# A change to a kernel

A Trainium2 kernel in raw Bass. Each change is traced through the code before it is run; then its result is given, and at the end why.

## The inputs

From the reference program:

~~~python
kernel_name = 'mk_decoder_postln_d2_seqx_r8_3a3897'
~~~

The reference program's inputs, by name, type and shape:

~~~text
x: float32 [32, 128, 128]
ctx_1024: float32 [32, 77, 128]
mask_Bx1x1xS2_if1: int32 [32, 1, 1, 77]
L0_attn_w_q: float32 [16, 64, 128]
L0_attn_w_k: float32 [16, 64, 128]
L0_attn_w_v: float32 [16, 64, 128]
L0_attn_w_o: float32 [128, 1024]
L0_xattn_Wq: float32 [128, 128]
L0_xattn_bq: float32 [128]
L0_xattn_Wk: float32 [128, 128]
L0_xattn_bk: float32 [128]
L0_xattn_Wv: float32 [128, 128]
L0_xattn_bv: float32 [128]
L0_xattn_Wo: float32 [128, 128]
L0_xattn_bo: float32 [128]
L0_xattn_w1: float32 [64, 3]
L0_xattn_b1: float32 [64]
L0_xattn_w2: float32 [64, 64]
L0_xattn_b2: float32 [64]
L0_xattn_w3: float32 [1, 64]
L0_xattn_b3: float32 [1]
L0_ffn_router_w: float32 [8, 128]
L0_ffn_expert_weights: float32 [8, 128, 128]
L1_attn_in_proj_w: float32 [512, 128]
L1_attn_conv_w: float32 [256, 1, 4]
L1_attn_conv_b: float32 [256]
L1_attn_x_proj_w: float32 [96, 256]
L1_attn_dt_proj_w: float32 [256, 64]
L1_attn_dt_proj_b: float32 [256]
L1_attn_A_log: float32 [256, 16]
L1_attn_D: float32 [256]
L1_attn_out_proj_w: float32 [128, 256]
L1_xattn_Wv: float32 [8, 8]
L1_xattn_Wk: float32 [8, 8]
L1_xattn_Wq: float32 [8, 8]
L1_xattn_Wo: float32 [128, 128]
L1_xattn_bo: float32 [128]
L1_ffn_gate_w: float32 [8, 128]
L1_ffn_w1: float32 [8, 128, 128]
L1_ffn_b1: float32 [8, 128]
L1_ffn_w2: float32 [8, 128, 128]
L1_ffn_b2: float32 [8, 128]
L1_ffn_w3: float32 [8, 128, 128]
L1_ffn_b3: float32 [8, 128]
L1_ffn_sw1: float32 [256, 128]
L1_ffn_sw2: float32 [256, 128]
L1_ffn_sw3: float32 [128, 256]
~~~

## The kernel

This version passes the check below. Parts that the changes do not touch are left out, as marked.

~~~python
from contextlib import ExitStack
import concourse.bass as bass
from concourse import mybir
F32 = mybir.dt.float32
BF16 = mybir.dt.bfloat16
I32 = mybir.dt.int32
ALU = mybir.AluOpType
ACT = mybir.ActivationFunctionType
X = mybir.AxisListType.X
P = 128
B = 32
G = 4
NG = B // G
W = G * P
SC = 77
EPS = 1e-5
AH, AD = 16, 64
XH, XD = 16, 8
E = 8
DI, NS, DR, KC = 256, 16, 64, 4
LOG_T_MIN, LOG_T_MAX = -2.302585092994046, 2.302585092994046
def stage_memory(nc, memory):
    return lambda name, shape, dtype=F32: memory.enter_context(nc.sbuf_tensor(name, shape, dtype))
# ... lines 24 to 52 left out
        last = dve.tensor_scalar(c.ys[:, j, :], c.resid[:, j, :], c.meanvar[:, j, 0:1], c.rstd[:, j:j + 1],
                                 ALU.subtract, ALU.mult)
# ... lines 55 to 58 left out
def tail_pool(c, pool, n, shifts=False):
    pool.wait_ge(c.var_done, n + 1)
    last = pool.tensor_tensor(c.rstd[:, :], c.var_eps[:, :], c.w["minus_half"][:, :], ALU.pow)
    if shifts:
        pool.drain()
        last = pool.tensor_tensor(c.shift[:, :], c.minus_mean[:, :], c.rstd[:, :], ALU.mult)
    last.then_inc(c.rstd_done, 1)
# ... lines 66 to 71 left out
        last = act.activation(c.ys[:, j, :], c.resid[:, j, :], ACT.Identity, scale=c.rstd[:, j:j + 1],
                              bias=c.shift[:, j:j + 1])
    last.then_inc(c.y_normed, 1)
def tail_pe(c, pe, n, bank):
    if c.last:
        return
    pe.wait_ge(c.y_normed, n + 1)
    for j in range(G):
        last = pe.transpose(bank[:, j * P:(j + 1) * P], c.ys[:, j, :], c.w["ident"][:, :])
    last.then_inc(c.y_transposed, 1)
def tail_act(c, act, n, bank):
    if c.last:
        return
    act.wait_ge(c.y_transposed, n + 2)
    act.activation(columns_of(c, n - c.n0), bank[:, :], ACT.Copy).then_inc(c.yT_copied, 1)
# ... lines 87 to 98 left out
def stored_before(c, engine):
    engine.wait_ge(c.y_stored, (c.n0 + 1) * 16)
# ... lines 101 to 103 left out
def sp_stage(c, sp, first=False):
    if first:
        load_x(c, sp, 0)
        load_late(c, sp)
    with sp.Fori(0, NG - 1) as g:
        if first:
            load_x(c, sp, g + 1)
        store_x(c, sp, g)
    store_x(c, sp, NG - 1)
    all_stored(c, sp)
    if first:
        sp.wait_ge(c.late_loaded, 16 * len(c.late))
def causal_attention(c, nc, stage):
    n0 = c.n0
    CH = 6
    S = 2 * G
    VARIANCE, RSTD, NORM, TAIL = 1, 2, 2, 4
    sem, bank = c.sem, c.bank
    memory = ExitStack()
    sb = stage_memory(nc, memory)
# ... lines 124 to 126 left out
    probs = sb("probs", [P, 4, 4, P])
# ... lines 128 to 155 left out
        def _(sp):
            sp_stage(c, sp, first=True)
        @block.gpsimd
        def _(pool):
            def normalise(g, s, half):
                q = 2 * s + half
                pool.wait_ge(sum_inverted, g * (2 * S) + (q + 1))
                pool.tensor_tensor(probs[:, q % 4, :, :], probs[:, q % 4, :, :],
                                   row_inv[:, q % 4, :].unsqueeze(2).broadcast_to([P, 4, P]),
                                   ALU.mult).then_inc(normed, 1)
            def steps(g, which, former, more):
                for s in which:
                    if exists(s, former, more):
                        normalise(g, s, 0)
                        normalise(g, s, 1)
                    if s == VARIANCE and former:
                        tail_pool(c, pool, g - 1 + n0)
            run(pool.Fori, lambda: None, steps)
# ... lines 174 to 364 left out
def cross_attention(c, nc, stage):
    n0 = c.n0
    tempered = stage == 1
    w = {k[3:]: v for k, v in c.w.items() if k.startswith("x0_" if tempered else "x1_")}
    NC = 4
    HC = XH // NC
    QF = HC * XD
# ... lines 372 to 378 left out
    sem, bank = c.sem, c.bank
    memory = ExitStack()
    sb = stage_memory(nc, memory)
    pre = f"s{stage}_"
# ... lines 383 to 385 left out
    probs = sb(pre + "probs", [P, G, XH, SC])
# ... lines 387 to 392 left out
    ring_bank = [bank(4), bank(5)]
    pv_bank = bank(6)
    ring_done, ring_free = sem(pre + "ring_done"), sem(pre + "ring_free")
# ... lines 396 to 400 left out
    zeros_set, mask_ready, xs_biased = sem(pre + "zeros_set"), sem(pre + "mask_ready"), sem(pre + "xs_biased")
# ... lines 402 to 417 left out
        inv_t_ready, scaled = sem(pre + "inv_t_ready"), sem(pre + "scaled")
# ... lines 419 to 441 left out
        def __init__(self, k, g, base, half):
            self.k, self.g, self.base, self.half, self.order = k, g, base, half, entries_of(k)
            self.former = entries_of(k - 1)
# ... lines 445 to 472 left out
    with nc.Block() as block:
# ... lines 474 to 520 left out
            def scale(at, j):
                i, slot, own = at.at(j, EXP), (at.k + (j - EXP) // G) % 2, (j - EXP) % G
                pool.wait_ge(pv_done, i + 5)
                pool.tensor_tensor(probs[:, own, :, :], raw[:, slot * G + own, :, :],
                                   inv_t[:, own, :].unsqueeze(2).broadcast_to([P, XH, SC]),
                                   ALU.mult).then_inc(scaled, 1)
# ... lines 527 to 630 left out
            def turn(at, j, k):
                i = at.at(j, TURN)
                if k == 0:
                    pe.wait_ge(normed, i + 1)
                entry(at.number(f"turn{j}_{k}"))
                out = ring_bank[at.slot(f"turn{j}_{k}")]
                for m in range(HC):
                    last = pe.transpose(out[0:SC, m * P:(m + 1) * P], probs[:, (j - TURN) % G, k * HC + m, :],
                                        c.w["ident"][:, :])
                last.then_inc(ring_done, 1)
# ... lines 641 to 810 left out
        def _(dve):
            def shift(at, j):
# ... lines 813 to 856 left out
            def variance(n):
                dve.drain()
                for j in range(G):
                    dve.bn_stats(c.bn[:, j, :], c.resid[:, j, :])
                dve.drain()
                for j in range(G):
                    dve.bn_aggr(c.meanvar[:, j, :], c.bn[:, j, :])
                dve.drain()
                if tempered:
                    dve.tensor_scalar(c.minus_mean[:, :], c.meanvar[:, :, 0], -1.0, None, ALU.mult)
                dve.tensor_scalar(c.var_eps[:, :], c.meanvar[:, :, 1], EPS, None, ALU.add).then_inc(c.var_done, 1)
# ... lines 868 to 888 left out
            if tempered:
                ones_credit(dve, [(sums_done, 2), (scaled, 8), (averaged, 2), (feats_ready, 1)])
            else:
                dve.wait_ge(mask_loaded, 16)
                dve.tensor_scalar(key_bias[:, :, :].rearrange("p b t -> p (b t)"), mask_int[:, :], 0, -1e20,
                                  ALU.is_equal, ALU.mult).then_inc(mask_ready, 1)
# ... lines 895 to 905 stand in the diff
    def logits(self, pe):
        c = self.c
        for b in range(c.early, B):
            last = pe.matmul(c.bank(0)[:, b * E:(b + 1) * E], c.xT_all[:, b * P:(b + 1) * P], self.weight[:, :],
                             start=True, stop=True)
        last.then_inc(self.logits_done, 1)
    def exponentials(self, act):
        act.wait_ge(self.shift_done, 1)
        act.activation(self.probs[:, :, :], self.shifted[:, :, :], ACT.Exp).then_inc(self.exp_done, 1)
    def choose(self, dve):
        c, wide = self.c, [P, B, E]
        logits = c.bank(0)[:, 0:B * E].rearrange("p (b e) -> p b e", b=B)
        order = c.w["expert_order"][:, :].unsqueeze(1).broadcast_to(wide)
        probs, left, key, chosen, best = self.probs, self.left, self.key, self.chosen, self.best
# ... lines 920 to 926 left out
        shifted, w = self.shifted, self.w
# ... lines 928 to 947 left out
        dve.tensor_tensor(probs[:, :, :], probs[:, :, :], spread(self.inverse), ALU.mult)
        dve.tensor_tensor(chosen[:, :, :], chosen[:, :, :], w[:, :, :], ALU.add)
        dve.drain()
        dve.tensor_tensor(w[:, :, :], probs[:, :, :], chosen[:, :, :], ALU.mult)
        dve.drain()
# ... lines 953 to 968 stand in the diff
    low_bank, high_bank = [bank(1), bank(3), bank(5)], [bank(2), bank(4), bank(6)]
# ... lines 970 to 1105 stand in the diff
    memory = ExitStack()
    sb = stage_memory(nc, memory)
    NSH = 2
    NI = NSH + E
    wT = sb("f_wT", [P, B * P], BF16)
    scaled = sb("f_scaled", [P, 2, W])
    hidden = sb("f_hidden", [P, 2, W])
    gate = sb("f_gate", [P, 2, W])
# ... lines 1114 to 1117 left out
    w_done, scaled_done = sem("f_w_done"), sem("f_scaled_done")
# ... lines 1119 to 1123 left out
    routing = Routing(c, sb, "f_r_", c.w["f_router"])
    parts, rest = sb("f_r_parts", [P, B, P], BF16), sb("f_r_rest", [P, B, E])
    zeros_set, split, turned, copied = sem("f_r_zeros_set"), sem("f_r_split"), sem("f_r_turned"), sem("f_r_copied")
# ... lines 1127 to 1133 left out
    with nc.Block() as block:
        @block.sync
        def _(sp):
            sp_stage(c, sp)
        @block.gpsimd
        def _(pool):
            def add(g, e):
                pool.wait_ge(product_done, g * NI + (NSH + e + 1))
                if e == 0:
                    pool.wait_ge(y_done, g + 1)
                    former = no_sum[:, :]
                else:
                    pool.wait_ge(added, g * E + (e + 2))
                    former = expert_sum[:, (e - 1) % 2, :]
                pool.tensor_tensor(expert_sum[:, e % 2, :], former, product[:, (NSH + e) % 2, :], ALU.add)\
                    .then_inc(added, 1)
            def group(g, tail):
                for e in range(E):
                    add(g, e)
                    if e == 1 and tail is not None:
                        tail_pool(c, pool, tail + n0, True)
            pool.memset(parts[:], 0.0).then_inc(zeros_set, 1)
            pool.memset(no_sum[:, :], 0.0)
            pool.drain()
            run(pool.Fori, group, lambda g: tail_pool(c, pool, g + n0, True))
        @block.tensor
        def _(pe):
# ... lines 1161 to 1171 left out
            def weight(g, s):
# ... lines 1173 to 1238 left out
        def _(act):
            def norm(g, two):
                n = g + n0
                if two[0] == 0:
                    act.wait_ge(c.rstd_done, n + 1)
                    act.wait_ge(c.y_stored, (n + 1) * 16)
                for j in two:
                    last = act.activation(c.ys[:, j, :], c.resid[:, j, :], ACT.Identity, scale=c.rstd[:, j:j + 1],
                                          bias=c.shift[:, j:j + 1])
                if two[-1] == G - 1:
                    last.then_inc(c.y_normed, 1)
            def activate(g, s):
# ... lines 1251 to 1256 left out
                act.activation(hidden[:, s % 2, :], h_bank[s % 2][:, :], ACT.Silu,
                               bias=c.w["f_b1"][:, e:e + 1] if s >= NSH else 0.0).then_inc(hidden_done, 1)
                if s >= NSH:
                    act.wait_ge(gate_done, n + 1)
                    act.wait_ge(product_done, g * NI + (s - 1))
                    act.activation(gate[:, s % 2, :], gate_bank[s % 2][:, :], ACT.Identity,
                                   bias=c.w["f_b3"][:, e:e + 1]).then_inc(gate_copied, 1)
# ... lines 1264 to 1280 left out
        def _(dve):
            def scale(g, s):
                e = s - NSH
                dve.wait_ge(w_done, g * E + (e + 1))
                dve.scalar_tensor_tensor(scaled[:, e % 2, :], w_bank[e % 2][:, :], 0.0, columns_of(c, g),
                                         ALU.max, ALU.mult).then_inc(scaled_done, 1)
# ... lines 1287 to 1312 left out
            def variance(g):
                for j in range(G):
                    dve.bn_aggr(c.meanvar[:, j, :], c.bn[:, j, :])
                dve.drain()
                dve.tensor_scalar(c.minus_mean[:, :], c.meanvar[:, :, 0], -1.0, None, ALU.mult)
                dve.tensor_scalar(c.var_eps[:, :], c.meanvar[:, :, 1], EPS, None, ALU.add).then_inc(c.var_done, 1)
# ... lines 1319 to 1355 left out
            def split_weights():
# ... lines 1357 to 1359 left out
                high, mid, low = (parts[:, :, i * 32:i * 32 + E] for i in range(3))
                dve.wait_ge(zeros_set, 1)
# ... lines 1362 to 1367 left out
                dve.tensor_tensor(low, rest[:, :, :], mid, ALU.subtract).then_inc(split, 1)
            ones_credit(dve, [(masked, 2), (added, 2), (shared_summed, 2), (y_done, 1)])
            routing.choose(dve)
            split_weights()
# ... lines 1372 to 1379 stand in the diff
    TD = DI // P
    U = 4 * G
    R, RD = 4, 4
    LOG_EXP = "natural_log_exp_and_others"
    ENTRIES = ["in0", "dt", "delta0", "delta1", "z0", "z1"]
    NE = len(ENTRIES)
    BC = 2 * NS
    u = sb("m_u", [P, TD, W])
    z, gate = sb("m_z", [P, TD, W]), sb("m_gate", [P, TD, W])
    dt_in = sb("m_dt_in", [DR, W])
    bc, rest, rest2 = sb("m_bc", [3 * BC, W]), sb("m_rest", [3 * BC, W]), sb("m_rest2", [3 * BC, W])
    high, mid = sb("m_high", [3 * BC, W], BF16), sb("m_mid", [3 * BC, W], BF16)
# ... lines 1392 to 1399 left out
    delta, du = sb("m_delta", [P, TD, W]), sb("m_du", [P, TD, W])
    minus_a, diagonal = sb("m_minus_a", [P, TD, NS]), sb("m_diagonal", [P, TD, P])
    decay, state = sb("m_decay", [P, RD, 2, W]), sb("m_state", [P, R, 2, W])
    c_wide = sb("m_c_wide", [P, NS, W])
    c_dram = nc.dram_tensor("m_c_scratch", (NS, W), F32, kind="Internal").ap()
    zeros_set, a_exp, setup_done = sem("m_zeros_set"), sem("m_a_exp"), sem("m_setup_done")
    ring_done, ring_free = sem("m_ring_done"), sem("m_ring_free")
    in1_done, in1_copied = sem("m_in1_done"), sem("m_in1_copied")
    gate_done, u_done, whole_done = sem("m_gate_done"), sem("m_u_done"), sem("m_whole_done")
    bc_turned, bc_copied = sem("m_bc_turned"), sem("m_bc_copied")
    rest_done, mid_done, rest2_done, parts_ready = sem("m_rest_done"), sem("m_mid_done"), sem("m_rest2_done"), sem("m_parts_ready")
# ... lines 1411 to 1416 left out
    decay_done, drive_done, scanned = sem("m_decay_done"), sem("m_drive_done"), sem("m_scanned")
    skip_done = sem("m_skip_done")
    read_done, summed, y_ready = sem("m_read_done"), sem("m_summed"), sem("m_y_ready")
# ... lines 1420 to 1425 stand in the diff
        return columns.rearrange("p (j t) -> p j t", j=G)
    def number(h, name):
        return h * NE + ENTRIES.index(name)
# ... lines 1429 to 1435 left out
    with nc.Block() as block:
        @block.sync
        def _(sp):
# ... lines 1439 to 1441 left out
            def load_c(g, q, former):
# ... lines 1443 to 1445 left out
                if former:
                    sp.wait_ge(read_done, 2 * (g * U + (4 * q + 4 - U + R)))
# ... lines 1448 to 1453 left out
            def group(g, h, tail):
                load_c(g, 3, tail is not None)
                if tail is not None:
                    store_x(c, sp, tail)
                if h is not None:
# ... lines 1459 to 1464 stand in the diff
        @block.gpsimd
        def _(pool):
            def add_linear(h):
# ... lines 1468 to 1470 left out
                pool.tensor_tensor(positive[:, :, :], positive[:, :, :], lost[:, :, :], ALU.add).then_inc(linear_done, 1)
            def read_unit(g, k):
                pool.wait_ge(scanned, g * U + (k + 1 + SCAN_CREDIT))
# ... lines 1474 to 1478 left out
            def group(g, h, tail):
                for k in range(U):
# ... lines 1481 to 1483 left out
                    if k == 10 and h is not None:
                        add_linear(h)
            for buffer in (decay, parts):
                last = pool.memset(buffer[:], 0.0)
# ... lines 1488 to 1493 stand in the diff
            def entry(h, name, products):
                pe.wait_ge(ring_free, number(h, name) + 1)
                for i, (rows, weights, operand) in enumerate(products):
# ... lines 1497 to 1503 stand in the diff
                    elif former:
                        pe.wait_ge(bc_copied, h)
                        pe.wait_ge(rest_done, h)
# ... lines 1507 to 1511 left out
            def front_step(h, k, former):
                if k < 4:
                    convolve(h, k // 2, (0, 1) if k % 2 == 0 else (2, 3), former)
                if k == 5:
                    pe.wait_ge(u_done, h * TD + TD)
                    entry(h, "dt", [(DR, c.w["m_x_proj"][:, t, 0:DR], u[:, t, :]) for t in range(TD)])
                for t in range(TD):
                    if k == 6 + t:
                        pe.wait_ge(ring_free, number(h, "dt") + 2)
                        entry(h, f"delta{t}", [(P, c.w["m_dt"][0:DR, t * P:(t + 1) * P], dt_in[:, :])])
                    if k == 9 + t:
                        entry(h, f"z{t}", [(P, c.w["m_in"][:, (TD + t) * P:(TD + t + 1) * P], columns_of(c, h))])
                if k == 11:
                    if former:
                        pe.wait_ge(c.yT_copied, h + n0)
# ... lines 1527 to 1533 stand in the diff
                pe.wait_ge(scanned, g * U + (k - 1 + SCAN_CREDIT))
                if k == 0:
                    pe.wait_ge(parts_ready, g + 1)
# ... lines 1537 to 1541 left out
            def skip(g, t):
                pe.wait_ge(y_ready, g * TD + (t + 1))
                pe.matmul(sum_bank[t][:, :], diagonal[:, t, :], u[:, t, :], start=True, stop=False).then_inc(skip_done, 1)
            def sum_state(g, k):
                for i in range(2):
                    pe.wait_ge(read_done, 2 * (g * U + (k + R)) + (i + 1))
# ... lines 1548 to 1550 left out
            def project_out(g, more):
                pe.wait_ge(y_ready, g * TD + 4)
                pe.wait_ge(c.resid_done, g + n0 + 1)
                if more:
                    pe.wait_ge(in1_copied, g + 3)
                for j in range(G):
                    for t in range(TD):
# ... lines 1558 to 1565 stand in the diff
                for k in range(U):
                    if k + 1 < U:
                        broadcast_b(g, k + 1)
                    elif h is not None:
# ... lines 1570 to 1580 left out
                    if k == 9 and tail is not None:
                        tail_pe(c, pe, tail + n0, c.y_bank)
            def tail(g):
                for k in range(U - 2, U):
# ... lines 1585 to 1592 stand in the diff
            def taken(h, name):
                act.wait_ge(ring_done, number(h, name) + 1)
                return ring_bank
            def front_step(h, k, former):
                if k == 4:
                    if former:
# ... lines 1599 to 1606 stand in the diff
                if k == 5:
                    act.activation(dt_in[:, :], taken(h, "dt")[0:DR, :], ACT.Copy).then_inc(ring_free, 1)
                for t in range(TD):
                    if k == 6 + t:
                        src = taken(h, f"delta{t}")
                        bias = c.w["m_dt_bias"][:, t:t + 1]
                        act.activation(exp_v[:, t, :], src[:, :], ACT.Abs, bias=bias).then_inc(abs_done, 1)
                        act.activation(positive[:, t, :], src[:, :], ACT.Relu, bias=bias).then_inc(ring_free, 1)
                if k == 8:
                    act.wait_ge(abs_done, h * TD + TD)
                    act.activation(exp_v[:, :, :], exp_v[:, :, :], ACT.Exp, scale=-1.0).then_inc(exp_v_done, 1)
                if k == 9:
                    act.wait_ge(exp_v_done, h + 1)
                    act.activation(one_plus[:, :, :], exp_v[:, :, :], ACT.Identity, bias=plus_one[:, :]).then_inc(one_plus_done, 1)
                if k == 10:
                    act.wait_ge(one_plus_done, h + 1)
                    act.activation(whole[:, :, :], one_plus[:, :, :], ACT.Identity, bias=minus_one[:, :]).then_inc(whole_done, 1)
                    act.wait_ge(whole_done, h + 1)
                    act.activation(log_part[:, :, :], one_plus[:, :, :], ACT.Ln).then_inc(log_done, 1)
                for t in range(TD):
                    if k == 9 + t:
                        act.activation(z[:, t, :], taken(h, f"z{t}")[:, :], ACT.Copy).then_inc(ring_free, 1)
                if k == 11:
                    act.wait_ge(bc_turned, h + 1)
# ... lines 1631 to 1638 stand in the diff
                if k == 15:
                    act.wait_ge(rest2_done, h + 1)
                    if former:
                        act.wait_ge(b_done, h * U)
# ... lines 1643 to 1645 left out
            def decays(g, k):
                t = k % 2
                act.wait_ge(delta_done, g + 1)
                act.wait_ge(scanned, g * U + (k - RD + 1 + SCAN_CREDIT))
                for i in range(2):
                    n = k // 2 * 2 + i
# ... lines 1652 to 1659 stand in the diff
            def group(g, h, tail):
                for k in range(U):
                    if k + 2 < U:
                        decays(g, k + 2)
                    if k == 4:
                        act.wait_ge(y_ready, g * TD + TD)
                        act.activation(gate[:, :, :], z[:, :, :], ACT.Silu).then_inc(gate_done, 1)
# ... lines 1667 to 1672 left out
                    if h is not None:
                        front_step(h, k, True)
                    if k + 2 >= U and h is not None:
                        decays(h, k + 2 - U)
# ... lines 1677 to 1694 stand in the diff
            def make_delta(h, former):
                dve.wait_ge(linear_done, h + 1)
                dve.wait_ge(log_done, h + 1)
                if former:
                    dve.wait_ge(decay_done, h * U)
                dve.tensor_tensor(delta[:, :, :], positive[:, :, :], log_part[:, :, :], ALU.add).then_inc(delta_done, 1)
# ... lines 1701 to 1751 left out
            dve.tensor_scalar(minus_a[:, :, :], minus_a[:, :, :], -1.0, None, ALU.mult)
            dve.tensor_tensor(in_taps[:, :, :], in_taps[:, :, :], c.w["m_in"][:, 0:DI].unsqueeze(1).broadcast_to([P, KC, DI]),
                              ALU.mult)
# ... lines 1755 to 1760 stand in the diff
    memory.close()
KEPT = ["ident", "part_rows", "minus_half"]
EARLY = ["causal", "a_wq", "a_wk", "a_wv", "a_wo"]
WEIGHTS = {
# ... lines 1765 to 1778 left out
    "x0_select": ([P, 3, 3], F32), "x0_feat_bias": ([3, 1], F32),
    "x0_w1": ([3, 64], F32), "x0_b1": ([64, 1], F32), "x0_w2": ([64, P], F32), "x0_b2": ([64, 1], F32),
    "x0_w3": ([64, P], F32), "x0_b3": ([P, 1], F32),
# ... lines 1782 to 1788 stand in the diff
    c.dram = dram
    c.out_dram = out.rearrange("b p d -> p b d")
    c.sem = nc.alloc_semaphore
    c.sb = lambda name, shape, dtype=F32: nc.alloc_sbuf_tensor(name, shape, dtype)
    psum = nc.alloc_psum_tensor("psum", [P, 8, 512], F32)
    c.psum = psum
    c.bank = lambda i: psum[:, i, :]
    c.y_bank = c.bank(7)
    early_memory = ExitStack()
    late = [name for name in WEIGHTS if name not in EARLY + KEPT]
# ... lines 1799 to 1802 left out
    c.x_all = c.sb("x_all", [P, B, P])
    c.xT_all = c.sb("xT_all", [P, B * P])
    c.ctxTs = c.sb("ctxTs", [P, G * SC])
    c.ys = c.sb("ys", [P, G, P])
    c.resid = c.sb("resid", [P, G, P])
    c.bn = c.sb("bn", [P, G, 6])
    c.meanvar = c.sb("meanvar", [P, G, 2])
    c.var_eps = c.sb("var_eps", [P, G])
    c.rstd = c.sb("rstd", [P, G])
    c.shift, c.minus_mean = c.sb("shift", [P, G]), c.sb("minus_mean", [P, G])
# ... lines 1813 to 1816 left out
    c.late = late
    c.resid_done = c.sem("resid_done")
    c.var_done, c.rstd_done = c.sem("var_done"), c.sem("rstd_done")
    c.y_normed, c.y_transposed = c.sem("y_normed"), c.sem("y_transposed")
    c.y_stored, c.yT_copied = c.sem("y_stored"), c.sem("yT_copied")
    c.xs_loaded, c.xTs_loaded, c.xTs_used = c.sem("xs_loaded"), c.sem("xTs_loaded"), c.sem("xTs_used")
    c.ctx_loaded = c.sem("ctx_loaded")
    with nc.Block() as block:
        @block.sync
        def _(sp):
            ones_credit(sp, [(c.resid_done, 1), (c.y_stored, 16), (c.y_transposed, 1),
                             (c.yT_copied, 1), (c.xTs_used, 1)])
            for name in KEPT + EARLY:
                sp.dma_start(c.w[name][:], dram[name]).then_inc(c.early_loaded, 16)
            sp.wait_ge(c.early_loaded, 16 * len(KEPT + EARLY))
            if stages[0] != 0:
                load_late(c, sp)
                sp.wait_ge(c.late_loaded, 16 * len(late))
        @block.gpsimd
        def _(pool):
            pool.memset(c.zeros16[:, :], 0.0)
        @block.vector
        def _(dve):
            dve.wait_ge(c.early_loaded, 16 * len(KEPT + EARLY))
            dve.tensor_copy(c.ident16[:, :], c.w["ident"][:, :])
            dve.tensor_copy(c.part_rows[:, :], c.w["part_rows"][:, :])
            dve.tensor_copy(c.causal16[:, :].rearrange("p (m t) -> p m t", m=G),
                            c.w["causal"][:, :].unsqueeze(1).broadcast_to([P, G, P]))
# ... lines 1845 to 1857 stand in the diff
def block_diagonal(weight):
    import numpy as np
    out = np.zeros((P, P), weight.dtype)
# ... lines 1861 to 1917 left out
def kernel(**inputs):
# ... lines 1919 to 1923 left out
    dram = {name: nc.dram_tensor("in_" + name, v.shape, mybir.dt.from_np(v.dtype), kind="ExternalInput").ap()
# ... lines 1925 to 1929 left out
~~~

## The check

Each version is built for the chip and then run in the instruction-level simulator with its race detector on. The run must end, and the outputs must be finite and agree with the reference within bounds. A version can fail by a data race, a semaphore race, a deadlock, NaN or inf, wrong values, a read of memory that it has not written, or a refusal by the build. The simulator fills memory that was never written with NaN and refuses most reads of bytes that still belong to an earlier tile.

## Change 1, to the kernel above

~~~diff
--- before.py
+++ after.py
@@ -895,11 +895,15 @@
             run(dve.Fori, lambda: None, body)
     memory.close()
 class Routing:
-    def __init__(self, c, sb, pre, weight):
+    def __init__(self, c, sb, pre, weight, lent=None):
         self.c, self.weight = c, weight
         wide = [P, B, E]
-        self.shifted, self.probs, self.chosen, self.w = (sb(pre + name, wide) for name in ("shifted", "probs", "chosen", "w"))
-        self.left, self.key = sb(pre + "left", wide), sb(pre + "key", wide)
+        if lent is None:
+            self.shifted, self.probs, self.chosen, self.w = (sb(pre + name, wide) for name in ("shifted", "probs", "chosen", "w"))
+            self.left, self.key = sb(pre + "left", wide), sb(pre + "key", wide)
+        else:
+            self.shifted, self.probs, self.chosen, self.w, self.left, self.key = (
+                array.rearrange("p (b e) -> p b e", b=B) for array in lent["routing"])
         self.best, self.total, self.inverse = (sb(pre + name, [P, B]) for name in ("best", "total", "inverse"))
         self.logits_done, self.shift_done, self.exp_done = (c.sem(pre + name)
                                                             for name in ("logits_done", "shift_done", "exp_done"))
@@ -953,16 +957,14 @@
 def broadcast_weight(c, pe, out, wT, g, e):
     return pe.matmul(out[:, :], c.part_rows[:, e:e + 1].broadcast_to([P, P]), wT[:, bass.ds(g * W, W)],
                      start=True, stop=True)
-def linear_experts(c, nc, stage):
-    n0 = c.n0
+def linear_experts(c, sb, lent, n0):
     sem, bank = c.sem, c.bank
-    memory = ExitStack()
-    sb = stage_memory(nc, memory)
     S = 3
     H = E // 2
-    routing = Routing(c, sb, "e_r_", c.w["e_router"])
+    routing = Routing(c, sb, "e_r_", c.w["e_router"], lent)
     bias, top_sum = sb("e_bias", [P, B]), sb("e_top_sum", [P, B])
-    rows, scaled = sb("e_rows", [P, 2, G, P]), sb("e_scaled", [P, 2, G, H, P])
+    rows = lent["rows"].rearrange("p t (j d) -> p t j d", j=G)
+    scaled = lent["scaled"].rearrange("p r i c -> p (r i c)").rearrange("p (b j h d) -> p b j h d", b=2, j=G, h=H)
     low_done, high_done = sem("e_low_done"), sem("e_high_done")
     low_added, scaled_done = sem("e_low_added"), sem("e_scaled_done")
     w_ready, biased, summed = sem("e_w_ready"), sem("e_biased"), sem("e_summed")
@@ -970,136 +972,139 @@
     experts = c.w["e_experts"]
     def seq(g, j):
         return g * G + j
-    with nc.Block() as block:
-        @block.sync
-        def _(sp):
-            sp_stage(c, sp)
-        @block.gpsimd
-        def _(pool):
-            def add(g):
-                p = g % 2
-                pool.wait_ge(scaled_done, (g + 1) * G)
-                pool.tensor_tensor(scaled[:, p, :, 0:2, :], scaled[:, p, :, 0:2, :], scaled[:, p, :, 2:4, :], ALU.add)
-                pool.drain()
-                pool.tensor_tensor(scaled[:, p, :, 0, :], scaled[:, p, :, 0, :], scaled[:, p, :, 1, :], ALU.add)
-                pool.drain()
-                pool.wait_ge(low_added, (g + 1) * G)
-                pool.tensor_tensor(rows[:, p, :, :], rows[:, p, :, :], scaled[:, p, :, 0, :], ALU.add)\
-                    .then_inc(c.resid_done, 1)
-            for g in range(NG):
-                if g > 0:
-                    tail_pool(c, pool, g - 1 + n0, True)
-                add(g)
-            tail_pool(c, pool, NG - 1 + n0, True)
-        @block.tensor
-        def _(pe):
-            def products(b):
-                x = c.xT_all[:, b * P:(b + 1) * P]
-                if b >= S:
-                    pe.wait_ge(low_added, b - S + 1)
-                pe.matmul(low_bank[b % S][:, :], x, experts[:, 0:H, :].rearrange("p e d -> p (e d)"), start=True, stop=True)\
-                    .then_inc(low_done, 1)
-                if b >= S:
-                    pe.wait_ge(scaled_done, b - S + 1)
-                pe.matmul(high_bank[b % S][:, :], x, experts[:, H:E, :].rearrange("p e d -> p (e d)"), start=True, stop=True)\
-                    .then_inc(high_done, 1)
-            def turn(g):
-                pe.wait_ge(c.yT_copied, g + n0 + 1)
-                tail_pe(c, pe, g + n0, c.y_bank)
-            routing.logits(pe)
-            for g in range(NG):
-                for j in range(G):
-                    products(seq(g, j))
-                    if j == 1 and g >= 2:
-                        turn(g - 2)
-            turn(NG - 2)
-            turn(NG - 1)
-        @block.scalar
-        def _(act):
-            def scale(g, j):
-                b, p = seq(g, j), g % 2
-                if j == 0 and g >= 2:
-                    act.wait_ge(c.y_normed, g - 2 + n0 + 1)
-                if j == 0 and g == NG - 1:
-                    stored_before(c, act)
-                act.activation(rows[:, p, j, :], c.x_all[:, b, :], ACT.Identity, bias=bias[:, b:b + 1]).then_inc(biased, 1)
-                act.wait_ge(high_done, b + 1)
-                if j == 0 and g >= 2:
-                    act.wait_ge(c.resid_done, g - 2 + n0 + 2)
-                for e in range(H):
-                    last = act.activation(scaled[:, p, j, e, :], high_bank[b % S][:, e * P:(e + 1) * P], ACT.Copy,
-                                          scale=routing.w[:, b, H + e:H + e + 1])
-                last.then_inc(scaled_done, 1)
-            def norm(g):
-                n = g + n0
-                act.wait_ge(c.rstd_done, n + 1)
-                act.wait_ge(c.y_stored, (n + 1) * 16)
-                act.wait_ge(c.y_transposed, n + 1)
-                for j in range(G):
-                    last = act.activation(c.ys[:, j, :], rows[:, g % 2, j, :], ACT.Identity, scale=c.rstd[:, j:j + 1],
-                                          bias=c.shift[:, j:j + 1])
-                last.then_inc(c.y_normed, 1)
-            routing.exponentials(act)
-            act.wait_ge(w_ready, 1)
-            for g in range(NG):
-                for j in range(G):
-                    scale(g, j)
-                    if j == 2 and g >= 1:
-                        norm(g - 1)
-                    if j == 2 and g >= 2:
-                        tail_act(c, act, g - 2 + n0, c.y_bank)
-            tail_act(c, act, NG - 2 + n0, c.y_bank)
-            norm(NG - 1)
-            tail_act(c, act, NG - 1 + n0, c.y_bank)
-        @block.vector
-        def _(dve):
-            def finish():
-                wide = [P, B, E]
-                w, scratch = routing.w, routing.shifted
-                dve.tensor_reduce(top_sum[:, :], w[:, :, :], X, ALU.add)
+    def on_sync(sp, following=None):
+        sp_stage(c, sp)
+    def on_gpsimd(pool, following=None):
+        def add(g, two):
+            p, some = g % 2, slice(two[0], two[-1] + 1)
+            pool.wait_ge(scaled_done, seq(g, two[-1]) + 1)
+            pool.tensor_tensor(scaled[:, p, some, 0:2, :], scaled[:, p, some, 0:2, :], scaled[:, p, some, 2:4, :], ALU.add)
+            pool.drain()
+            pool.tensor_tensor(scaled[:, p, some, 0, :], scaled[:, p, some, 0, :], scaled[:, p, some, 1, :], ALU.add)
+            pool.drain()
+            pool.wait_ge(low_added, seq(g, two[-1]) + 1)
+            last = pool.tensor_tensor(rows[:, p, some, :], rows[:, p, some, :], scaled[:, p, some, 0, :], ALU.add)
+            if two[-1] == G - 1:
+                last.then_inc(c.resid_done, 1)
+        for g in range(NG):
+            add(g, (0, 1))
+            if g > 0:
+                tail_pool(c, pool, g - 1 + n0, True)
+            add(g, (2, 3))
+        pool.wait_ge(c.y_normed, NG - 2 + n0 + 1)
+        tail_pool(c, pool, NG - 1 + n0, True)
+    def on_tensor(pe, following=None):
+        def products(b):
+            x = c.xT_all[:, b * P:(b + 1) * P]
+            if b >= S:
+                pe.wait_ge(low_added, b - S + 1)
+            pe.matmul(low_bank[b % S][:, :], x, experts[:, 0:H, :].rearrange("p e d -> p (e d)"), start=True, stop=True)\
+                .then_inc(low_done, 1)
+            if b >= S:
+                pe.wait_ge(scaled_done, b - S + 1)
+            pe.matmul(high_bank[b % S][:, :], x, experts[:, H:E, :].rearrange("p e d -> p (e d)"), start=True, stop=True)\
+                .then_inc(high_done, 1)
+        def turn(g):
+            pe.wait_ge(c.yT_copied, g + n0 + 1)
+            tail_pe(c, pe, g + n0, c.y_bank)
+        routing.logits(pe)
+        for g in range(NG):
+            for j in range(G):
+                products(seq(g, j))
+                if j == 1 and g >= 2:
+                    turn(g - 2)
+        pe.wait_ge(scaled_done, B - 2)
+        following(0, 4)
+        turn(NG - 2)
+        following(4, 8)
+        turn(NG - 1)
+    def on_scalar(act, following=None):
+        def scale(g, j):
+            b, p = seq(g, j), g % 2
+            if j == 0 and g >= 2:
+                act.wait_ge(c.y_normed, g - 2 + n0 + 1)
+            if j == 0 and g == NG - 1:
+                stored_before(c, act)
+            act.activation(rows[:, p, j, :], c.x_all[:, b, :], ACT.Identity, bias=bias[:, b:b + 1]).then_inc(biased, 1)
+            act.wait_ge(high_done, b + 1)
+            if j == 0 and g >= 2:
+                act.wait_ge(c.resid_done, g - 2 + n0 + 2)
+            for e in range(H):
+                last = act.activation(scaled[:, p, j, e, :], high_bank[b % S][:, e * P:(e + 1) * P], ACT.Copy,
+                                      scale=routing.w[:, b, H + e:H + e + 1])
+            last.then_inc(scaled_done, 1)
+        def norm(g):
+            n = g + n0
+            act.wait_ge(c.rstd_done, n + 1)
+            act.wait_ge(c.y_stored, (n + 1) * 16)
+            act.wait_ge(c.y_transposed, n + 1)
+            for j in range(G):
+                last = act.activation(c.ys[:, j, :], rows[:, g % 2, j, :], ACT.Identity, scale=c.rstd[:, j:j + 1],
+                                      bias=c.shift[:, j:j + 1])
+            last.then_inc(c.y_normed, 1)
+        routing.exponentials(act)
+        act.wait_ge(w_ready, 1)
+        for g in range(NG):
+            for j in range(G):
+                scale(g, j)
+                if j == 2 and g >= 2:
+                    tail_act(c, act, g - 2 + n0, c.y_bank)
+            if g >= 1:
+                norm(g - 1)
+        following(0, 5)
+        tail_act(c, act, NG - 2 + n0, c.y_bank)
+        following(5, 8)
+        norm(NG - 1)
+        following(8, 9)
+        tail_act(c, act, NG - 1 + n0, c.y_bank)
+    def on_vector(dve, following=None):
+        def finish():
+            wide = [P, B, E]
+            w, scratch = routing.w, routing.shifted
+            dve.tensor_reduce(top_sum[:, :], w[:, :, :], X, ALU.add)
+            dve.drain()
+            dve.tensor_scalar(top_sum[:, :], top_sum[:, :], 1e-6, None, ALU.add)
+            dve.drain()
+            dve.reciprocal(routing.inverse[:, :], top_sum[:, :])
+            dve.drain()
+            dve.tensor_tensor(w[:, :, :], w[:, :, :], routing.inverse[:, :].unsqueeze(2).broadcast_to(wide), ALU.mult)
+            dve.drain()
+            dve.tensor_tensor(scratch[:, :, :], routing.probs[:, :, :], w[:, :, :], ALU.mult)
+            dve.drain()
+            dve.tensor_reduce(bias[:, :], scratch[:, :, :], X, ALU.add).then_inc(w_ready, 1)
+            dve.drain()
+        def add_low(g, two):
+            p = g % 2
+            for j in two:
+                dve.wait_ge(low_done, seq(g, j) + 1)
+                dve.wait_ge(biased, seq(g, j) + 1)
+            for e in range(H):
+                for j in two:
+                    b = seq(g, j)
+                    last = dve.scalar_tensor_tensor(rows[:, p, j, :], low_bank[b % S][:, e * P:(e + 1) * P],
+                                                    routing.w[:, b, e:e + 1], rows[:, p, j, :], ALU.mult, ALU.add)
+                    if e == H - 1:
+                        last.then_inc(low_added, 1)
                 dve.drain()
-                dve.tensor_scalar(top_sum[:, :], top_sum[:, :], 1e-6, None, ALU.add)
-                dve.drain()
-                dve.reciprocal(routing.inverse[:, :], top_sum[:, :])
-                dve.drain()
-                dve.tensor_tensor(w[:, :, :], w[:, :, :], routing.inverse[:, :].unsqueeze(2).broadcast_to(wide), ALU.mult)
-                dve.drain()
-                dve.tensor_tensor(scratch[:, :, :], routing.probs[:, :, :], w[:, :, :], ALU.mult)
-                dve.drain()
-                dve.tensor_reduce(bias[:, :], scratch[:, :, :], X, ALU.add).then_inc(w_ready, 1)
-                dve.drain()
-            def add_low(g, two):
-                p = g % 2
-                for j in two:
-                    dve.wait_ge(low_done, seq(g, j) + 1)
-                    dve.wait_ge(biased, seq(g, j) + 1)
-                for e in range(H):
-                    for j in two:
-                        b = seq(g, j)
-                        last = dve.scalar_tensor_tensor(rows[:, p, j, :], low_bank[b % S][:, e * P:(e + 1) * P],
-                                                        routing.w[:, b, e:e + 1], rows[:, p, j, :], ALU.mult, ALU.add)
-                        if e == H - 1:
-                            last.then_inc(low_added, 1)
-                    dve.drain()
-            def variance(g):
-                dve.wait_ge(c.resid_done, g + n0 + 2)
-                for j in range(G):
-                    dve.bn_stats(c.bn[:, j, :], rows[:, g % 2, j, :])
-                dve.drain()
-                for j in range(G):
-                    dve.bn_aggr(c.meanvar[:, j, :], c.bn[:, j, :])
-                dve.drain()
-                dve.tensor_scalar(c.minus_mean[:, :], c.meanvar[:, :, 0], -1.0, None, ALU.mult)
-                dve.tensor_scalar(c.var_eps[:, :], c.meanvar[:, :, 1], EPS, None, ALU.add).then_inc(c.var_done, 1)
-            routing.choose(dve)
-            finish()
-            for g in range(NG):
-                add_low(g, (0, 1))
-                if g >= 1:
-                    variance(g - 1)
-                add_low(g, (2, 3))
-            variance(NG - 1)
-    memory.close()
+        def variance(g):
+            dve.wait_ge(c.resid_done, g + n0 + 2)
+            for j in range(G):
+                dve.bn_stats(c.bn[:, j, :], rows[:, g % 2, j, :])
+            dve.drain()
+            for j in range(G):
+                dve.bn_aggr(c.meanvar[:, j, :], c.bn[:, j, :])
+            dve.drain()
+            dve.tensor_scalar(c.minus_mean[:, :], c.meanvar[:, :, 0], -1.0, None, ALU.mult)
+            dve.tensor_scalar(c.var_eps[:, :], c.meanvar[:, :, 1], EPS, None, ALU.add).then_inc(c.var_done, 1)
+        routing.choose(dve)
+        finish()
+        for g in range(NG):
+            add_low(g, (0, 1))
+            if g >= 1:
+                variance(g - 1)
+            add_low(g, (2, 3))
+        variance(NG - 1)
+    return on_sync, on_gpsimd, on_tensor, on_scalar, on_vector
 def gated_experts(c, nc, stage):
     n0 = c.n0
     sem, bank = c.sem, c.bank
@@ -1372,8 +1377,8 @@
             copy_turned()
             run(dve.Fori, group, after)
     memory.close()
-def mamba(c, nc, stage):
-    n0 = c.n0
+def experts_and_mamba(c, nc, stage):
+    n0 = c.n0 + NG
     sem, bank = c.sem, c.bank
     memory = ExitStack()
     sb = stage_memory(nc, memory)
@@ -1420,6 +1425,12 @@
     out_done = sem("m_out_done")
     ring_bank, sum_bank, late_bank = bank(6), [bank(4), bank(5)], c.y_bank
     SCAN_CREDIT = 5
+    halves = [array[:, t, :] for array in (gate, du) for t in range(TD)]
+    lent = {"rows": y, "scaled": state,
+            "routing": [half[:, i * B * E:(i + 1) * B * E] for half in halves for i in range(2)][0:6]}
+    on_sync, on_gpsimd, on_tensor, on_scalar, on_vector = linear_experts(c, sb, lent, n0 - NG)
+    def late(h, former):
+        return late_bank if former else bank(0)
     def drive_banks(k):
         return c.psum[:, 2 * (k % 2):2 * (k % 2) + 2, :]
     def by_sequence(columns):
@@ -1459,6 +1470,8 @@
                     store_c(h)
                     for q in range(3):
                         load_c(h, q, True)
+            on_sync(sp)
+            c.n0 = n0
             ones_credit(sp, [(c_stored, 16)])
             run(sp.Fori, front, group, lambda g: store_x(c, sp, g))
             all_stored(c, sp)
@@ -1488,6 +1501,9 @@
             pool.memset(plus_one[:, :], 1.0)
             last = pool.memset(minus_one[:, :], -1.0)
             last.then_inc(zeros_set, 1)
+            c.n0 = n0 - NG
+            on_gpsimd(pool)
+            c.n0 = n0
             run(pool.Fori, add_linear, group, lambda g: tail_pool(c, pool, g + n0, True))
         @block.tensor
         def _(pe):
@@ -1497,7 +1513,7 @@
                     last = pe.matmul(ring_bank[0:rows, :], weights, operand, start=(i == 0), stop=(i == len(products) - 1))
                 last.then_inc(ring_done, 1)
             def convolve(h, t, shifts, former):
-                out = (ring_bank, late_bank)[t]
+                out = (ring_bank, late(h, former))[t]
                 if shifts[0] == 0:
                     if t == 0:
                         pe.wait_ge(ring_free, number(h, "in0") + 1)
@@ -1527,7 +1543,7 @@
                     else:
                         pe.wait_ge(in1_copied, h + 1)
                     for t in range(TD):
-                        last = pe.matmul(late_bank[0:3 * BC, :], c.w["m_x_proj"][:, t, DR:DR + 3 * BC], u[:, t, :],
+                        last = pe.matmul(late(h, former)[0:3 * BC, :], c.w["m_x_proj"][:, t, DR:DR + 3 * BC], u[:, t, :],
                                          start=(t == 0), stop=(t == TD - 1))
                     last.then_inc(bc_turned, 1)
             def broadcast_b(g, k):
@@ -1558,8 +1574,14 @@
                         last = pe.matmul(c.y_bank[:, j * P:(j + 1) * P], y[:, t, j * P:(j + 1) * P],
                                          c.w["m_out"][:, t, :], start=(t == 0), stop=(t == TD - 1))
                 last.then_inc(out_done, 1)
+            def beside_experts(first, end):
+                if first == 0:
+                    pe.wait_ge(zeros_set, 1)
+                    pe.wait_ge(setup_done, 1)
+                for k in range(first, end):
+                    front_step(0, k, False)
             def front(h):
-                for k in range(U):
+                for k in range(8, U):
                     front_step(h, k, False)
                 broadcast_b(h, 0)
             def group(g, h, tail):
@@ -1585,8 +1607,9 @@
                     sum_state(g, k)
                 project_out(g, False)
                 tail_pe(c, pe, g + n0, c.y_bank)
-            pe.wait_ge(zeros_set, 1)
-            pe.wait_ge(setup_done, 1)
+            c.n0 = n0 - NG
+            on_tensor(pe, beside_experts)
+            c.n0 = n0
             run(pe.Fori, front, group, tail)
         @block.scalar
         def _(act):
@@ -1599,8 +1622,8 @@
                         act.wait_ge(skip_done, h * TD)
                     src = taken(h, "in0")
                     act.wait_ge(in1_done, h + 1)
-                    for t, (bank, free) in enumerate(((src, ring_free), (late_bank, in1_copied))):
-                        act.activation(u[:, t, :], bank[:, :], ACT.Silu, bias=c.w["m_conv_bias"][:, t:t + 1]).then_inc(u_done, 1)
+                    for t, (out, free) in enumerate(((src, ring_free), (late(h, former), in1_copied))):
+                        act.activation(u[:, t, :], out[:, :], ACT.Silu, bias=c.w["m_conv_bias"][:, t:t + 1]).then_inc(u_done, 1)
                         act.wait_ge(u_done, h * TD + (t + 1))
                         act.sem_inc(free, 1)
                     act.preload_act_table_set(LOG_EXP)
@@ -1631,8 +1654,8 @@
                     act.wait_ge(c_stored, (h + 1) * 16)
                     if former:
                         act.wait_ge(c_loaded[3], h * 16)
-                    act.activation(high[:, :], late_bank[0:3 * BC, :], ACT.Copy)
-                    act.activation(bc[:, :], late_bank[0:3 * BC, :], ACT.Copy).then_inc(bc_copied, 1)
+                    act.activation(high[:, :], late(h, former)[0:3 * BC, :], ACT.Copy)
+                    act.activation(bc[:, :], late(h, former)[0:3 * BC, :], ACT.Copy).then_inc(bc_copied, 1)
                 if k == 13:
                     act.wait_ge(rest_done, h + 1)
                     act.activation(mid[:, :], rest[:, :], ACT.Copy).then_inc(mid_done, 1)
@@ -1652,8 +1675,11 @@
                     last = act.activation(by_sequence(decay[:, k % RD, i, :])[:, :, 1:], by_sequence(delta[:, t, :])[:, :, 1:],
                                           ACT.Exp, scale=minus_a[:, t, n:n + 1])
                 last.then_inc(decay_done, 1)
+            def beside_experts(first, end):
+                for k in range(first, end):
+                    front_step(0, k, False)
             def front(h):
-                for k in range(U):
+                for k in range(9, U):
                     front_step(h, k, False)
                 for k in range(2):
                     decays(h, k)
@@ -1677,18 +1703,18 @@
             def tail(g):
                 tail_act_norm(c, act, g + n0)
                 tail_act(c, act, g + n0, c.y_bank)
-            act.preload_act_table_set(LOG_EXP)
             act.activation(minus_a[:, :, :], c.w["m_a_log"][:, :, :], ACT.Exp).then_inc(a_exp, 1)
-            act.wait_ge(zeros_set, 1)
-            act.wait_ge(setup_done, 1)
             ones_credit(act, [(ring_free, 1)])
+            c.n0 = n0 - NG
+            on_scalar(act, beside_experts)
+            c.n0 = n0
             run(act.Fori, front, group, tail)
         @block.vector
         def _(dve):
             def front_step(h, k, former):
                 if k == 12:
                     dve.wait_ge(bc_copied, h + 1)
-                    dve.tensor_tensor(rest[:, :], late_bank[0:3 * BC, :], high[:, :], ALU.subtract).then_inc(rest_done, 1)
+                    dve.tensor_tensor(rest[:, :], late(h, former)[0:3 * BC, :], high[:, :], ALU.subtract).then_inc(rest_done, 1)
                 if k == 14:
                     dve.wait_ge(mid_done, h + 1)
                     dve.tensor_tensor(rest2[:, :], rest[:, :], mid[:, :], ALU.subtract).then_inc(rest2_done, 1)
@@ -1755,6 +1781,9 @@
             for t in range(TD):
                 last = dve.tensor_scalar(diagonal[:, t, :], c.w["ident"][:, :], c.w["m_d"][:, t:t + 1], None, ALU.mult)
             last.then_inc(setup_done, 1)
+            c.n0 = n0 - NG
+            on_vector(dve)
+            c.n0 = n0
             dve.wait_ge(zeros_set, 1)
             ones_credit(dve, [(scanned, SCAN_CREDIT), (read_done, 2 * R), (summed, R), (y_ready, TD), (out_done, 1)])
             run(dve.Fori, front, group, tail)
@@ -1782,7 +1811,7 @@
     "x1_wq": ([P, P], F32), "x1_wk": ([P, P], F32), "x1_wv": ([P, P], F32), "x1_wo": ([P, P], F32),
     "x1_bo": ([P, P], F32),
 }
-def decoder(nc, dram, out, stages=(0, 1, 2, 3, 4, 5)):
+def decoder(nc, dram, out, stages=(0, 1, 2, 4, 5)):
     c = Core()
     c.x_dram = dram["x"].rearrange("b p d -> p b d")
     c.xT_dram = dram["xT"]
@@ -1845,13 +1874,13 @@
     c.early = B - G
     for stage in stages:
         c.last = stage == stages[-1]
-        c.n0 = stages.index(stage) * NG
+        c.n0 = stage * NG
         c.ctx0 = sum(x in (1, 4) for x in stages[:stages.index(stage)]) * NG
         c.router = c.w["e_router" if stage < 2 else "f_router"]
         STAGES[stage](c, nc, stage)
         if stage == 0:
             early_memory.close()
-STAGES = {0: causal_attention, 1: cross_attention, 2: linear_experts, 3: mamba, 4: cross_attention,
+STAGES = {0: causal_attention, 1: cross_attention, 2: experts_and_mamba, 4: cross_attention,
           5: gated_experts}
 def by_block(rows):
     return rows.reshape(2, P, *rows.shape[1:]).swapaxes(0, 1)
~~~

### Trace

1. Hunks in order.
- `Routing` takes `lent`; six `[P, B, E]` arrays may be views.
- `linear_experts` returns five engine functions; `rows` is a view of `y`, `scaled` a view of `state`.
- Pool `add` is split into halves (0,1) and (2,3); a wait on `c.y_normed` precedes the last tail.
- PE gets `pe.wait_ge(scaled_done, B - 2)` and two `following` calls; ACT moves `norm(g-1)` to the end of each trip and gets three calls.
- `mamba` becomes `experts_and_mamba` with `n0 = c.n0 + NG`; `late(h, former)` is bank 0 for the first front, otherwise bank 7.
- All five engines run experts then mamba in one block; the PE and ACT fronts start at k = 8 and k = 9.
- ACT loses its waits on `zeros_set` and `setup_done` and one table preload.
- `stages` drops 3; `c.n0 = stage * NG`.

2. Numbers. Stage 2 gives `c.n0` = 16 and mamba `n0` = 24; stage 4 gives 32, as before. SP traces with `c.n0` = 16 for `on_sync(sp)`, then 24; each other engine sets 16 then 24. `tail_act` uses `n - c.n0`, so the expert tails give 0..7. `front_step` uses the closure `n0`. Router choice: `stage < 2` still gives `e_router` for stages 0 and 1.

3. Views. `scaled` needs 2·4·4·128 = 4096 elements; `state` has 4·2·512 = 4096. `rows` needs 2·4·128 = 1024, which `y` indexed `[:, t, j*P:...]` with TD = 2 gives. Routing takes 256-element halves: gate0, gate0, gate1, gate1, du0, du0. The definition of `y` is left out. New small arrays (bias, top_sum, best, total, inverse) cost 5·128 = 640 bytes; the total cannot be formed.

4. Does ACT's moved norm starve anything? Trip g = 2: `scale(2,0)` waits for `y_normed` of group 0, incremented by `norm(0)` at the end of trip 1. PE `turn(0)` after product j = 1 of g = 2 needs the same and gets it. `tail_act(0)` at j = 2 needs `turn(0)`. `norm(1)` waits for `y_transposed` of group 0, met by `turn(0)`. At g = 7 the pattern repeats for groups 5 and 6. No cycle.

5. Can Pool overwrite `rstd` before a norm reads it? `tail_pool(g-1)` follows `add(g,(0,1))`, which waits `scaled_done >= 4g+2`. ACT performs `norm(g-2)` before `scale(g,0)`, so it is past. The last one, group 7, has only scaled_done 32 behind it, which does not cover `norm(6)`; the added `pool.wait_ge(c.y_normed, NG - 2 + n0 + 1)` does, as y_normed carries no credit.

6. Half adds. Pool on j = 0,1 overlaps ACT and DVE on j = 2,3: different element ranges of `scaled` and `rows`. `low_added` is incremented once per j in order, so seq+1 is exact. The first half's last write has no increment, but the second half's `pool.drain()` precedes the instruction with `resid_done`. The Trainium skill (GPSIMD page) warns that Pool program order is not a barrier between cores; these operands keep their own partitions, and the drains stay between dependent steps. DVE overwrites `minus_mean` for group g after `resid_done` of g, later than `tail_pool(g-1)` and its following drains.

7. Bank 6. Expert high bank b%3 = 2 is bank 6, last used by b = 29. `scaled_done >= 30` covers b = 0..29, so the convolution into `ring_bank` starts after ACT's read. Bank 0 held the logits; DVE read them before `w_ready`, hence before any `scaled_done`. Low banks 1, 3, 5 and high banks 2, 4 are not touched by PE steps 0..7. This respects the bank × quadrant rule of the skill's PSUM page.

8. Hand-off run. ring_free has credit 1 from ACT, given before `on_scalar`. PE 0..3: in0 needs 1; in1 goes to bank 0. ACT k = 4 needs ring_done 1 and in1_done 1, then ring_free = 2 and in1_copied = 1. PE `turn(6)` needs `yT_copied` after `tail_act(5)` and y_normed of 6: both passed before ACT's k = 0. ACT `tail_act(6)` gets its transpose. PE k = 5: u_done 2, ring_free 2. ACT k = 5 makes 3; k = 6 delta0 needs 3, ACT makes 4; k = 7 delta1 needs 4, ACT makes 5. PE `turn(7)` needs y_normed of 7; ACT `norm(7)` follows k = 7 and needs only turn(6) and Pool's rstd. ACT k = 8 needs abs_done 2. `tail_act(7)` then follows turn(7). PE z0 at k = 9 needs 5. All met.

9. Is SP able to give `c_stored` its 16? `on_sync` waits only to issue the expert stores, all fed by norms 0..7; ACT asks for c_stored only at k = 11, after them. No cycle.

10. Removed ACT waits. `minus_a` and the taps come from DVE setup before `choose`; ACT waits `w_ready`, later on DVE behind drains. The Pool memsets precede `resid_done`, which ACT waits for from g = 2. PE keeps both waits inside `beside_experts`.

11. Bank 0 again: `broadcast_b(0,0)` writes drive banks 0 and 1. It waits `parts_ready >= 1`, following rest2_done, rest_done and ACT's copies, so both readers of bank 0 are through; DVE is also past its bank 1, 3, 5 reads. Banks 4, 5: `skip` waits for y_ready, whose credit DVE gives after `on_vector`.

12. Bank 7. For h = 1 the convolution waits `bc_copied >= 1`, after ACT's `tail_act(7)`. The in1_copied value `g + 3` looks one too high: it fits if `project_out(g)` runs in the next group, once h = g+2 has been copied; that call is left out, and the h = 0 increment still happens once.

13. View lifetimes. gate is rewritten at k = 4 of group 0 after `y_ready >= 2`, credited by DVE past its last `w` read; ACT's own reads are earlier. `state` is written by DVE scans after `variance(7)`, which waited for Pool's last add. `y` (rows) is read last by ACT `norm(7)`; its new writer line is left out, though the result depends on ACT's later fronts. `du` halves were DVE scratch.

14. Residual and xT. Front h = 0 reads columns of group 0; `turn(5)` in the loop required tail_act(4). x_all stores of groups 0..6 are covered by `norm(7)`'s y_stored wait, the last by mamba's own later waits.

15. Names: `bank` as loop variable became `out`, so `late` sees the outer function. The `.rearrange` on `y` and `state` without a slice is the one unfamiliar form; nothing printed refuses it. Table sets: k = 4 still preloads LOG_EXP before Abs, Exp and Ln; the skill's ScalarE page says loads are placed before activations that need them.

16. No fault found. The riskiest new access is PE's write of bank 6 while experts still run, closed by `pe.wait_ge(scaled_done, B - 2)`; next is Pool's last rstd write, closed by its y_normed wait. What remains is in unprinted lines. The forecast is a pass.

Verdict before the run: it passes the check (chance of passing: 81 in 100).

### Result

The version passed the check. It also gave the right result on a Trainium2 chip.

## Why change 1 passed

A near version failed with a data race:

~~~text
PsumBankConflict: PSUM bank conflict (core 0): PE WRITE(psum) and the earlier Activation READ(psum) both use PSUM bank 6, partitions 0-31, and nothing orders them: the earlier instruction is Activation instruction #1061 and engine PE is only synchronized with Activation instructions through #1057.
Prior Instruction I-8021 : ACT Activation out=[dt.float32@m_state_set+2944:[[4096, 128], [1, 128]]] in=[dt.float32@psum_set+3456:[[4096, 128], [1, 128]], 0, dt.float32@m_gate_set+1007:[[1024, 128], [1, 1]], 0] func=ActivationFunctionType.Copy  update:S[e_scaled_done]++1
[cut]
~~~

From that version to this one:

~~~diff
--- before.py
+++ after.py
@@ -1014,4 +1014,5 @@
                 if j == 1 and g >= 2:
                     turn(g - 2)
+        pe.wait_ge(scaled_done, B - 2)
         following(0, 4)
         turn(NG - 2)
~~~

The tightest place is PSUM bank 6. Expert sequences with `b % S == 2` use it as `high_bank[2]`, the last being b = 29. The same bank is mamba's `ring_bank`, which PE writes in `following(0, 4)` while ACT may still be scaling.

The near version lacked `pe.wait_ge(scaled_done, B - 2)`. Its message shows an ACT Copy reading `psum_set+3456`, which is 6·512 + 384: bank 6, slice e = 3. The output offset 2944 is 2048 + 512 + 384, so p = 1, j = 1, e = 3. The scale `m_gate_set+1007` is 768 + 29·8 + 7, so b = 29.

PE's last waits in `products` there were `low_added` and `scaled_done` at b - S + 1 = 29 for b = 31, which cover ACT's bank reads only through b = 28. The added wait needs 30, the increment attached to exactly the named read.

The deciding rule, two engines on one bank and the same partitions must be ordered, comes from the message and agrees with the skill's PSUM page. The second close place is the last `tail_pool`, held back by `pool.wait_ge(c.y_normed, NG - 2 + n0 + 1)`; no run without it is shown.

The trace in hindsight. The forecast was right. Step 7 decided it: b = 29 is the last user of bank 6, and `scaled_done >= 30` covers it. The near version's failure confirms that no other wait did. On recount, two side remarks are false, and neither touches the verdict. Step 15 says the loop variable `bank` became `out` so that `late` sees the outer function, but `late` is defined in `experts_and_mamba` and takes `bank` from there; a loop variable local to ACT's `front_step` could not change it. Step 8 says `norm(7)` needs only turn(6) and Pool's rstd, but it also waits for `c.y_stored`, as step 14 notes; SP supplies that store. The pass removes step 15's doubt about `.rearrange` on whole tensors, and step 3's open space total. Step 12 guessed where `project_out` is called, step 3 lacked the definition of `y` and step 13 its new writer, and step 14 leaned on stores whose code is left out; the run found no fault there, but the printed lines do not show why.

To carry over. When a following stage is started inside the previous one on the same engine, find for each PSUM bank it takes over the last reader in the old stage, and check that a wait covers that reader, directly or through a chain of later increments; a ring's regular wait stops short by the ring's depth.
